# A change to a kernel

A Trainium2 kernel in raw Bass. Each change is traced through the code before it is run; then its result is given, and at the end why.

## The inputs

From the reference program:

~~~python
kernel_name = 'mk_gnn_preln_d4_gnn_r16_dd09b7'
~~~

The reference program's inputs, by name, type and shape:

~~~text
x: float32 [6250, 128]
src: int32 [106250]
dst: int32 [106250]
edge_type_500: int32 [106250]
L0_gnn_rel_emb: float32 [500, 128]
L0_gnn_W_neighbor: float32 [128, 128]
L0_gnn_loop_weight: float32 [128, 128]
L1_gnn_W_in: float32 [128, 256]
L1_gnn_b_in: float32 [256]
L1_gnn_router_W: float32 [3, 512, 8]
L1_gnn_router_b: float32 [3, 8]
L1_gnn_weak_W: float32 [3, 4, 256, 256]
L1_gnn_weak_b: float32 [3, 4, 256]
L1_gnn_strong_W1: float32 [3, 4, 256, 512]
L1_gnn_strong_b1: float32 [3, 4, 512]
L1_gnn_strong_W2: float32 [3, 4, 512, 256]
L1_gnn_strong_b2: float32 [3, 4, 256]
L1_gnn_conf_W: float32 [3, 256, 1]
L1_gnn_conf_b: float32 [3, 1]
L1_gnn_W_out: float32 [256, 128]
L1_gnn_b_out: float32 [128]
L2_gnn_W1: float32 [128, 128]
L2_gnn_b1: float32 [128]
L2_gnn_W2: float32 [128, 1]
L2_gnn_b2: float32 [1]
L2_gnn_W4: float32 [128, 128]
L2_gnn_b4: float32 [128]
L3_gnn_Wl: float32 [3, 128, 128]
L3_gnn_bl: float32 [3, 128]
L3_gnn_Wr: float32 [3, 128, 128]
~~~

## The kernel

This version passes the check below. Parts that the changes do not touch are left out, as marked.

~~~python
import concourse.bass as bass
from concourse import mybir
from contextlib import ExitStack, contextmanager
N = 6250
E = 106250
D = 128
H = 256
RELS = 500
NE = 8
NW = 4
P = 128
GROUP = 4
WIN = 64
RING = 16
# ... lines 15 to 21 stand in the diff
GCOLS = SETS * P
NB = -(-N // P) + 1
SPARE_BLOCK = NB - 1
NPAD = NB * P
SPARE = SPARE_BLOCK * P
# ... lines 27 to 29 left out
BIASES = 2 * NW * H
NODE_BLOCKS = NB - 1
TINY = 16
TINY_BLOCKS = NODE_BLOCKS * P // TINY
LANES = 3
FINE = 32
CHUNKS = 7
BLOCKS_PER_CHUNK = NODE_BLOCKS // CHUNKS
HALF_COLS = BLOCKS_PER_CHUNK * P // 2
BATCH = 7
# ... lines 40 to 42 left out
LANE_TARGETS = ((0, 11), (3, 16), (10, 16))
# ... lines 44 to 51 left out
B16 = mybir.dt.bfloat16
PARTS = 3
YH = 2 * D
# ... lines 55 to 59 left out
AX = mybir.AxisListType
@contextmanager
def phase(nc, bank, *names, pool_dmas=()):
    assert len(names) <= len(bank), len(names)
# ... lines 64 to 70 left out
def turns(eng, first, end):
    yield from range(first, end)
class Chain:
    def __init__(self, eng, sem):
        self.eng, self.sem, self.n = eng, sem, 0
# ... lines 76 to 79 left out
class Results:
    def __init__(self, sem, names):
        self.sem, self.names = sem, names.split()
        assert len(set(self.names)) == len(self.names)
    def at(self, name, i):
# ... lines 85 to 87 left out
class Maker:
    def __init__(self, eng, mine, i):
        self.eng, self.mine, self.i, self.next = eng, mine, i, 0
# ... lines 91 to 96 left out
    def need(self, results, name):
        self.eng.wait_ge(results.sem, results.at(name, self.i))
# ... lines 99 to 101 left out
        self.eng.nop(nofuse=True)
def gnn_kernel(nc, t, out):
    ctx = ExitStack()
    with ctx:
# ... lines 106 to 110 left out
        gathered = [ctx.enter_context(nc.semaphore(f"gathered{k}")) for k in range(RING)]
        for some in (bank, gathered):
# ... lines 113 to 121 left out
        rows256 = [dram(f"rows256_{k}", [NPAD, H]) for k in range(2)]
        parts128 = [dram(f"parts128_{k}", [NPAD, PARTS * D], B16) for k in range(2)]
        parts256 = [dram(f"parts256_{k}", [NPAD, PARTS * H], B16) for k in range(2)]
        rows_yh = dram("rows_yh", [NPAD, YH])
        parts_yb = dram("parts_yb", [NPAD, PARTS * D], B16)
# ... lines 127 to 152 left out
        zeros = sb("zeros", [P, P])
# ... lines 154 to 157 left out
        far = sb("far", [1, 3], I32)
# ... lines 159 to 162 left out
        def setup():
            with ExitStack() as tmp:
                ip = tmp.enter_context(psum("setup_ps", [P, 8, 512]))
                stage = acc[:, :, :].rearrange("p a n -> p (a n)")
                at = [0]
                def part(n, rows=P):
                    at[0] += n
                    return stage[0:rows, at[0] - n:at[0]]
# ... lines 171 to 176 left out
                basef = part(GCOLS, 1)
                minr = part(STEPS, 1)
# ... lines 179 to 190 left out
                with phase(nc, bank, "zeroed", "loaded", "filled", "pool_own", "consts", "own_s", "masked",
# ... lines 192 to 224 left out
                    def _(pool):
# ... lines 226 to 228 left out
                        nc.gpsimd.memset(zeros[:, :], 0.0)
# ... lines 230 to 235 left out
                        nc.gpsimd.iota(stepr, pattern=[[1, STEPS]], base=0, channel_multiplier=0,
# ... lines 237 to 252 left out
                    def _(dve):
# ... lines 254 to 259 left out
                        own(nc.vector.tensor_reduce(least, v, AX.X, ALU.min))
                        own(nc.vector.tensor_reduce(most, v, AX.X, ALU.max))
                        own(nc.vector.tensor_tensor(v, v, least.unsqueeze(2).to_broadcast([P, SETS, ROW]), ALU.subtract))
                        own(nc.vector.tensor_tensor(most, most, least, ALU.subtract))
                        own(nc.vector.tensor_reduce(span, most, AX.X, ALU.max))
                        dve.wait_ge(transposed, 1)
                        nc.vector.tensor_copy(wini, ip[0:SETS, 6, 0:P]).then_inc(spilled, 1)
                        for k, dst in ((0, src_idx), (1, rel), (2, types)):
                            for a in range(SETS):
                                own(nc.vector.tensor_copy(
                                    dst[:, a * ROW:(a + 1) * ROW].rearrange("p (g q) -> p q g", q=GROUP),
                                    ip[:, SETS * k + a, :].rearrange("p (q g) -> p q g", q=GROUP)))
                        own(nc.vector.tensor_reduce(morer, ip[0:1, 7, 0:P], AX.X, ALU.max))
                        own(nc.vector.tensor_copy(spani, morer))
                        own(nc.vector.tensor_scalar(more[0:1, 0:1], spani, WIN.bit_length() - 1, None,
                                                    ALU.logical_shift_right))
                        own(nc.vector.tensor_copy(mayber, more[0:1, 0:1]))
# ... lines 277 to 284 stand in the diff
                        own(nc.vector.tensor_reduce(lastr, touch, AX.X, ALU.max))
                        own(nc.vector.tensor_tensor(lastr, lastr, br, ALU.subtract))
                        own(nc.vector.tensor_tensor_scan(timer, lastr, lastr, 0.0, ALU.max, ALU.max))
                        own(nc.vector.tensor_tensor(timer, timer, br, ALU.add))
                        own(nc.vector.tensor_scalar(mayber, mayber, float(2 * STEPS), 1.0, ALU.mult, ALU.add))
                        own(nc.vector.tensor_scalar(timer, timer, mayber, None, ALU.add))
                        own(nc.vector.tensor_tensor(hit, timer.unsqueeze(1).to_broadcast([1, STEPS, NB]),
                                                    stepr.unsqueeze(2).to_broadcast([1, STEPS, NB]), ALU.is_equal))
                        own(nc.vector.tensor_reduce(tailr, hit.rearrange("o s b -> o (s b)"), AX.X, ALU.add))
                        own(nc.vector.tensor_copy(tail_start[0:1, :], tailr))
                        own(nc.vector.tensor_scalar(br, br, float(-SPARE_BLOCK), None, ALU.add))
                        own(nc.vector.tensor_tensor(hit, hit, br.unsqueeze(1).to_broadcast([1, STEPS, NB]), ALU.mult))
                        own(nc.vector.tensor_reduce(blockr, hit, AX.X, ALU.add))
                        nc.vector.tensor_scalar(step_block[0:1, :], blockr, float(SPARE_BLOCK), None, ALU.add)
# ... lines 299 to 311 left out
        def first_norm():
            with ExitStack() as tmp:
# ... lines 314 to 321 left out
                with phase(nc, bank, "own_s", "var_s", "root", "scaled", "h_done", "first", "second", "left", "third",
                           "stored") as (block, sems):
                    own_s, var_s, root, scaled, h_done, first, second, left, third, stored = sems
                    @block.vector
                    def _(dve):
# ... lines 327 to 343 left out
                        for q in range(parts):
                            some = slice(q * per, (q + 1) * per)
                            dve.wait_ge(first, q + 1)
                            nc.vector.tensor_tensor(r_nodes[:, some, :], h_nodes[:, some, :], cut[:, some, 0, :],
                                                    ALU.subtract).then_inc(left, 1)
                            dve.wait_ge(second, q + 1)
                            nc.vector.tensor_tensor(cut[:, some, 2, :], r_nodes[:, some, :], cut[:, some, 1, :],
                                                    ALU.subtract).then_inc(third, 1)
                    @block.scalar
                    def _(act):
# ... lines 354 to 356 left out
                        for q in range(parts):
                            with act.Fori(q * per, (q + 1) * per) as b:
                                one = bass.ds(b, 1)
                                nc.scalar.activation(h_nodes[:, one, :].rearrange("p b d -> p (b d)"),
                                                     x_nodes[:, one, :].rearrange("p b d -> p (b d)"),
                                                     ACT.Relu, bias=shift[:, one], scale=rstd[:, one]).then_inc(h_done, 1)
                            some = slice(q * per, (q + 1) * per)
                            act.wait_ge(h_done, per * (q + 1))
                            nc.scalar.copy(cut[:, some, 0, :], h_nodes[:, some, :]).then_inc(first, 1)
                            act.wait_ge(left, q + 1)
                            nc.scalar.copy(cut[:, some, 1, :], r_nodes[:, some, :]).then_inc(second, 1)
                    @block.sync
                    def _(sp):
                        for q in range(parts):
                            some = slice(q * per, (q + 1) * per)
                            nodes = slice(q * per * P, (q + 1) * per * P)
                            sp.wait_ge(h_done, per * (q + 1))
                            sp.dma_start(rows128[0][nodes, :].rearrange("(b p) d -> p b d", p=P),
                                         h_nodes[:, some, :]).then_inc(stored, 16)
                            sp.wait_ge(third, q + 1)
                            sp.dma_start(parts128[0][nodes, :].rearrange("(b p) d -> p b d", p=P),
                                         cut[:, some, :, :].rearrange("p b c d -> p b (c d)")).then_inc(stored, 16)
                        sp.wait_ge(stored, 32 * parts)
# ... lines 380 to 394 left out
        def next_round():
            with phase(nc, bank, "none") as (block, _sems):
                @block.vector
                def _(dve):
                    nc.vector.tensor_scalar(iota_row[:, :], iota_row[:, :], float(WIN), None, ALU.add)
                    nc.vector.tensor_scalar(iota_col[:, :], iota_col[:, :], float(WIN), None, ALU.add)
                    nc.vector.tensor_scalar(win[0:1, :], win[0:1, :], WIN, SPARE, ALU.add, ALU.min)
        def edge_pass(table, width, work, edge_net=None, prologue=None):
            first_round()
            n_sums = 2
            rounds = nc.values_load(more[0:1, 0:1], min_val=0, max_val=NPAD // WIN) + 1
            with ExitStack() as tmp:
                ring = tmp.enter_context(sbuf("ring", [P, RING, YH], FP) if edge_net
                                         else sbuf("ring", [P, RING, PARTS * width], B16))
                onehot = tmp.enter_context(sbuf("onehot", [P, 2, HALF, WIN], FP if edge_net else B16))
                idx = tmp.enter_context(sbuf("idx", [P, 2, HALF], I32))
                sums = tmp.enter_context(psum("sums", [P, 2, 512]))
                bufs = work.buffers(tmp)
# ... lines 413 to 415 left out
                if edge_net:
                    (w2, b2) = edge_net
                    onehot_t = tmp.enter_context(sbuf("onehot_t", [WIN, 2, HALF * P], B16))
                    relb = tmp.enter_context(sbuf("relb", [WIN, 2, HALF * P]))
                    ywin = tmp.enter_context(sbuf("ywin", [WIN, GROUPS, PARTS * D], B16))
# ... lines 421 to 425 left out
                    names += ["rel_loaded0", "rel_loaded1", "z_done", "net_own", "dot_done", "weight_done",
                              "weighted"] + [f"ywin_loaded{g}" for g in range(GROUPS)]
                def programs(block, sems, loop):
                    sem = dict(zip(names, sems))
                    tiles_done, added, finished = sem["tiles_done"], sem["added"], sem["finished"]
# ... lines 431 to 442 stand in the diff
                        def when_due(load):
                            return load if work.LATE and eng is not nc.sync else load()
                        def block_at(i):
                            return eng.value_load(step_block[0:1, bass.ds(i, 1)], min_val=0, max_val=SPARE_BLOCK)
                        if loop == "edges":
# ... lines 448 to 468 stand in the diff
                            work.credits(eng)
                            with eng.Fori(0, LAST + 1 - start) as i:
                                b = nc.s_assert_within(start + i, 0, LAST, skip_runtime_bounds_check_because="i ends at LAST")
                                for _ in work.part(eng, i, when_due(lambda: b), None):
                                    pass
                                if work.LATE:
                                    for _ in work.late_part(eng, i, b):
                                        pass
                    BANKS_FREE = 2
                    @block.gpsimd
# ... lines 479 to 485 stand in the diff
                                    pool.wait_ge(idx_ready, i * 2 + (h + 1))
                                pool.wait_ge(tiles_done, i * RING + (k + 1))
                                pool.nop(nofuse=True)
                                nc.gpsimd.indirect_dma_start(
                                    ring[:, k, :], None, table,
# ... lines 491 to 493 left out
                    def _(act):
# ... lines 495 to 497 left out
                        def load_targets(i, h):
                            act.dma_start(relb[:, h, :].rearrange("p (g j) -> p g j", j=ROW),
                                          rel_rows[bass.ds(i * GROUPS + h * 2, 2), :].unsqueeze(0).to_broadcast((WIN, 2, ROW))
                                          ).then_inc(sem[f"rel_loaded{h}"], 16)
                        def load_window(i, g):
                            w = act.value_load(win[0:1, bass.ds(i * GROUPS + g, 1)], min_val=0, max_val=SPARE)
                            act.wait_ge(tiles_done, i * RING + GROUP * (g + 1))
                            act.dma_start(ywin[:, g, :], parts_yb[bass.ds(w, WIN), :]).then_inc(sem[f"ywin_loaded{g}"], 16)
# ... lines 506 to 508 left out
                        def tile(i, k):
                            g, q = divmod(k, GROUP)
                            if k % HALF == stage_at:
# ... lines 512 to 514 left out
                                stage(i, k // HALF, (i + 1) * RING + k // HALF * HALF)
                            if edge_net and q == 0:
                                if g % 2 == 0:
                                    load_rel(i + 1, g // 2)
                                load_window(i + (g + 2) // GROUPS, (g + 2) % GROUPS)
                                act.wait_ge(sem["dot_done"], i * GROUPS + (g + 1))
# ... lines 521 to 524 left out
                                stage(0, h, h * HALF)
                            if edge_net:
                                for k in range(2):
                                    load_targets(0, k)
                                    load_window(0, k)
# ... lines 530 to 537 stand in the diff
                            prologue(sp, sem["small_loaded"], sem["large_loaded"], sem["down_loaded"])
                        over(sp, lambda i, k: None)
                    @block.vector
                    def _(dve):
                        def one_hots(i, h):
                            dve.wait_ge(tiles_done, i * RING + HALF * (h + 1))
                            cols = rel[:, bass.ds(i * RING + h * HALF, HALF)].unsqueeze(2).to_broadcast([P, HALF, WIN])
                            places = iota_row[:, :].unsqueeze(1).to_broadcast([P, HALF, WIN])
                            if edge_net:
                                dve.wait_ge(sem[f"rel_loaded{h}"], i * 16 + 16)
# ... lines 548 to 550 left out
                        def dots(i, g):
                            n = i * (2 * GROUPS) + 2 * g
                            k = g * GROUP
                            dve.wait_ge(sem["z_done"], i * GROUPS + (g + 1))
# ... lines 555 to 562 left out
                            nc.vector.tensor_reduce(dot[:, g % 2, :], hidden[:, :, :], AX.X,
                                                    ALU.add).then_inc(sem["dot_done"], 1)
                        def tile(i, k, ahead=True):
                            g, q = divmod(k, GROUP)
                            if edge_net and q == 0:
                                dve.wait_ge(sem["weight_done"], i * GROUPS + (g + 1))
                                dve.wait_ge(tiles_done, i * RING + GROUP * (g + 3))
# ... lines 570 to 577 left out
                            if edge_net and (ahead or g < GROUPS - 1):
                                dots(i + (g + 1) // GROUPS, (g + 1) % GROUPS)
                            w = dve.value_load(win[0:1, bass.ds(i * GROUPS + g, 1)], min_val=0, max_val=SPARE)
                            dve.wait_ge(tiles_done, i * RING + (GROUP * (g + 1) + RING))
                            dve.wait_ge(added, i * GROUPS + (g + 2))
# ... lines 583 to 600 left out
                    def _(pe):
                        def tile_sum(ap, lhs, rhs, first, last=False):
                            return nc.tensor.matmul(ap, lhs, rhs, start=first, stop=last, skip_group_check=True)
                        def hidden_net(i, k):
# ... lines 605 to 608 left out
                            if q == 0:
                                pe.wait_ge(sem[f"ywin_loaded{g}"], i * 16 + 16)
# ... lines 611 to 615 left out
                        def net_tile(i, k, ahead=True):
# ... lines 617 to 623 left out
                            pe.wait_ge(added, i * GROUPS + (g + 1))
                            pe.wait_ge(sem["weighted"], i * GROUPS + (g + 1))
# ... lines 626 to 630 left out
                        def tile(i, k):
# ... lines 632 to 634 left out
                            if q == 0:
                                pe.wait_ge(added, i * GROUPS + (g + 1))
# ... lines 637 to 649 left out
                        if loop == "edges":
                            pe.sem_inc(tiles_done, RING)
# ... lines 652 to 664 left out
        class Work:
# ... lines 666 to 689 left out
            def part(self, eng, i, b, added):
                for e, f in ((nc.tensor, self.on_pe), (nc.scalar, self.on_act), (nc.vector, self.on_dve), (nc.sync, self.on_sp)):
                    if e is eng:
                        if not self.LATE:
                            eng.wait_ge(self.sem["finished"], i + 1)
                        yield from f(eng, Maker(eng, self.results(eng)[0], i), i, b, added)
# ... lines 696 to 703 left out
            def loads(self, m, pairs):
                m.apart()
                for dst, src in pairs:
                    m.eng.dma_start(dst, src).then_inc(self.sem["block_in"], 16)
# ... lines 708 to 713 left out
            def stored(self, m, stores):
                m.apart()
                for dst, src in stores:
                    m.eng.dma_start(dst, src).then_inc(self.sem["block_out"], 16)
# ... lines 718 to 745 left out
        def rows_of(table, b, lo=0, hi=None):
            return table[bass.ds(b * P, P), lo:(hi or table.shape[1])]
        class Layer0(Work):
# ... lines 749 to 791 left out
            def on_dve(self, dve, m, i, b, added):
# ... lines 793 to 818 left out
                m.done("next_row", nc.vector.tensor_tensor(s["row"][:, :], p["pc"][:, 0:H], self.b_in, ALU.add), wait=True)
# ... lines 820 to 839 left out
        class Layer1(Work):
# ... lines 841 to 1042 left out
            def late_pe(self, pe, m, i, b, routed):
# ... lines 1044 to 1054 left out
                if routed:
                    pe.wait_ge(self.dve.sem, self.dve.at("logits_sb", i + 1))
# ... lines 1057 to 1222 left out
                def part(name, shape, dt=FP):
                    return tmp.enter_context(sbuf(name, shape, dt))
# ... lines 1225 to 1311 left out
        def cols_of(b):
            at = b % BLOCKS_PER_CHUNK * P
            return slice(at, at + P)
        def first_layer(block_base, column_of, places, begin, embp, wn, wl, w_in, b_in):
# ... lines 1316 to 1324 left out
            with ExitStack() as tmp:
                def part(name, shape, dt=FP):
                    return tmp.enter_context(sbuf(name, shape, dt))
# ... lines 1328 to 1334 left out
                far_f, bad = part("far_f", [1, 3]), part("bad", [1, 1])
# ... lines 1336 to 1339 left out
                spare = acc[:, :, :].rearrange("p a n -> p (a n)")[:, words:]
# ... lines 1341 to 1352 left out
                with phase(nc, bank, *names) as (block, sems):
# ... lines 1354 to 1371 left out
                    def _(sp):
                        def load_edges(b):
                            if b >= HELD:
                                sp.wait_ge(hot_done, BATCH * (b - HELD + 1))
                            for n in range(BATCH):
                                at = sp.value_load(begin[0:1, b * BATCH + n:b * BATCH + n + 1], min_val=0,
                                                   max_val=TCOLS * P - LANES * P)
                                sp.dma_start(held[:, b % HELD, n, :, :], codes[bass.ds(at, LANES * P), :]
                                             .rearrange("(j p) c -> p j c", p=P)).then_inc(sem[f"edges{b % HELD}"], 16)
                        def load_rows(h):
                            bs = blocks_of(h)
                            nodes = slice(bs[0] * P, (bs[-1] + 1) * P)
                            if h:
                                sp.wait_ge(by_pe.sem, by_pe.at("h2_t", h - 1))
                            sp.dma_start(h_in[:, 0:len(bs), :],
                                         rows128[0][nodes, :].rearrange("(b p) d -> p b d", p=P)).then_inc(sem["h_loaded"], 16)
                            if h:
                                sp.wait_ge(by_act.sem, by_act.at("h_row", h - 1))
# ... lines 1390 to 1392 left out
                        def store(h):
# ... lines 1394 to 1397 left out
                            sp.wait_ge(by_dve.sem, by_dve.at("rdeg_row", h))
                            sp.dma_start(rdeg_dram[:, h * HALF_COLS:(h + 1) * HALF_COLS], rdeg[:, :]).then_inc(rows_out, 16)
                            yield 9
                            sp.wait_ge(by_dve.sem, by_dve.at("new_x", h))
                            sp.dma_start(x_rows[nodes, :].rearrange("(b p) d -> p b d", p=P), x[:, 0:nb, :]).then_inc(rows_out, 16)
                            yield 19
                            sp.wait_ge(by_dve.sem, by_dve.at("row", h))
# ... lines 1405 to 1407 left out
                            sp.wait_ge(by_dve.sem, by_dve.at("cut2", h))
# ... lines 1409 to 1425 left out
                    def _(dve):
# ... lines 1427 to 1447 left out
                        def layer(h):
# ... lines 1449 to 1452 left out
                            at = h % 2 * HALF_COLS
# ... lines 1454 to 1462 left out
                            m.done("rdeg_row1", nc.vector.tensor_scalar(rdeg[:, :], deg[:, at:at + HALF_COLS], 1.0, None, ALU.max),
# ... lines 1464 to 1497 left out
                            for ps, lo in ((even_ps, 0), (odd_ps, 2)):
                                some = min(2, nb - lo)
                                ins = nc.vector.tensor_tensor(row[:, lo:lo + some, :],
                                                              ps[:, 0:some * H].rearrange("p (b d) -> p b d", d=H),
                                                              b_in.unsqueeze(1).to_broadcast([P, some, H]), ALU.add)
# ... lines 1503 to 1522 left out
                        nc.vector.tensor_reduce(total[:, :], tally[:, :], AX.X, ALU.add).then_inc(sem["summed"], 1)
                        dve.wait_ge(sem["totalled"], 1)
                        own = Chain(dve, sem["own_s"])
                        own(nc.vector.tensor_scalar(counts_hold[:, :], deg_ps[:, 0:1], float(E), None, ALU.is_equal))
# ... lines 1527 to 1533 stand in the diff
                    @block.tensor
                    def _(pe):
                        def sum_of(ap, lhs, rhs, first, last):
                            return nc.tensor.matmul(ap, lhs, rhs, start=first, stop=last, skip_group_check=True)
                        def window(w):
# ... lines 1539 to 1542 left out
                            def counts(j, lo, hi, first=False, last=False):
                                at = cut_at[j] - LANE_TARGETS[j][0] * NODE_BLOCKS
                                to = lo // (TINY // 2) * 512 + lo % (TINY // 2) * NODE_BLOCKS
                                return sum_of(counts_ps[:, k, to:to + (hi - lo) * NODE_BLOCKS],
                                              hot[:, k, j, 0:2, :].rearrange("p s c -> p (s c)"),
                                              hot_col[:, k, at + lo * NODE_BLOCKS:at + hi * NODE_BLOCKS], first, last)
# ... lines 1549 to 1557 left out
                        def product(h, i):
                            s = h % 2
                            if i < NODE_BLOCKS * PARTS:
                                b, c = divmod(i, PARTS)
                                return sum_of(agg_ps[:, 0:HALF_COLS], parts_in[:, b, c, :], sheets[s][:, b, :], i == 0, False)
                            i -= NODE_BLOCKS * PARTS
                            if i < REL_BLOCKS * PARTS:
                                m, c = divmod(i, PARTS)
# ... lines 1566 to 1607 left out
                        for g in range(halves + 2):
# ... lines 1609 to 1611 left out
                            for n in range(windows):
# ... lines 1613 to 1617 left out
                                if done == 0:
                                    pe.wait_ge(evicted, windows * (h + 1))
                                    if h:
                                        pe.wait_ge(by_act.sem, by_act.at("sums_in", h - 1))
                                upto = products * (n + 1 - PRODUCTS_FROM) // (windows - PRODUCTS_FROM)
                                if upto > products - REL_BLOCKS and h:
                                    pe.wait_ge(by_dve.sem, by_dve.at("deg1", h - 1))
# ... lines 1625 to 1632 left out
                    def _(act):
# ... lines 1634 to 1653 left out
                        def layer(h):
# ... lines 1655 to 1657 left out
                            at = h % 2 * HALF_COLS
# ... lines 1659 to 1662 left out
                            nc.scalar.copy(agg[:, at:at + HALF_COLS], agg_ps[:, 0:HALF_COLS])
                            m.done("sums_in", nc.scalar.copy(deg[:, at:at + HALF_COLS], deg_ps[:, 0:HALF_COLS]))
# ... lines 1665 to 1700 left out
        def far_sums(table, tmp, relations=None):
            ring = tmp.enter_context(sbuf("far_ring", [P, GROUP, PARTS * D], B16))
            hot = tmp.enter_context(sbuf("far_hot", [P, GROUP, WIN], B16))
            idx = tmp.enter_context(sbuf("far_idx", [P, 2, GROUP], I32))
            if relations is not None:
                rel_ring = tmp.enter_context(sbuf("far_rel", [P, GROUP, PARTS * D], B16))
                ones16 = tmp.enter_context(sbuf("far_ones", [P, P], B16))
            two = 1 if relations is None else 2
            with ExitStack() as own:
# ... lines 1710 to 1719 left out
                    @block.gpsimd
                    def _(pool):
                        nc.gpsimd.memset(acc[:, 0, :], 0.0)
                rounds = nc.values_load(far[0:1, 0:1], min_val=1, max_val=NPAD // WIN + 1)
                with nc.Fori(0, rounds):
# ... lines 1725 to 1731 stand in the diff
                            with act.Fori(0, steps(act)) as i:
                                act.wait_ge(added, i + 1)
                                act.nop(nofuse=True)
                                if relations is not None:
                                    nc.scalar.copy(idx[:, 1, :], types[:, bass.ds(i * GROUP, GROUP)])
                                nc.scalar.copy(idx[:, 0, :], src_idx[:, bass.ds(i * GROUP, GROUP)]).then_inc(idx_ready, 1)
                        @block.gpsimd
                        def _(pool):
                            with pool.Fori(0, steps(pool)) as i:
                                pool.wait_ge(idx_ready, i + 1)
                                for k in range(GROUP):
                                    pool.nop(nofuse=True)
                                    nc.gpsimd.indirect_dma_start(
                                        ring[:, k, :], None, table,
# ... lines 1746 to 1754 left out
                        def _(dve):
                            with dve.Fori(0, steps(dve)) as i:
# ... lines 1757 to 1760 left out
                                w = dve.value_load(win[0:1, bass.ds(i, 1)], min_val=0, max_val=SPARE)
# ... lines 1762 to 1784 left out
        def blocks_again(work):
            with ExitStack() as tmp:
                bufs = work.buffers(tmp)
                names = ["added", "finished", "block_in", "block_out", "pe_result", "act_result", "dve_result"]
                with phase(nc, bank, *names) as (block, sems):
                    work.bind(dict(zip(names, sems)), bufs, False)
                    def over(eng):
                        start = eng.value_load(far[0:1, 2:3], min_val=0, max_val=SPARE_BLOCK)
                        work.credits(eng)
                        with eng.Fori(0, SPARE_BLOCK + 1 - start) as i:
                            b = nc.s_assert_within(start + i, 0, SPARE_BLOCK,
                                                   skip_runtime_bounds_check_because="i ends at SPARE_BLOCK")
# ... lines 1797 to 1810 left out
        def dense_pass(l, w3, bufs):
# ... lines 1812 to 1822 left out
            with ExitStack() as tmp:
                ps = tmp.enter_context(psum("agg_ps", [P, 2, 512]))
                xt_ps, xw_ps, aw_ps, sq_ps = (tmp.enter_context(psum(n, [P, 512])) for n in ("xt_ps", "xw_ps", "aw_ps", "sq_ps"))
                with phase(nc, bank, *names) as (block, sems):
                    sem = dict(zip(names, sems))
                    @block.sync
                    def _(sp):
                        for k in range(UNITS):
                            some = slice(k * per, (k + 1) * per)
# ... lines 1832 to 1898 left out
                    def _(act):
                        for g in range(halves + 1):
                            h = g - 1
                            if g:
                                at = h % 2 * HALF_COLS
# ... lines 1904 to 1919 left out
                            if g:
# ... lines 1921 to 1924 left out
                                if last_layer:
                                    act.dma_start(out[nodes, :].rearrange("(b p) d -> p b d", p=P),
                                                  bufs["result"][:, h % 2, 0:len(bs), :]).then_inc(sem[f"stored{h % 2}"], 16)
                                else:
                                    act.dma_start(parts128[(l + 1) % 2][nodes, :].rearrange("(b p) d -> p b d", p=P),
                                                  nxt[:, bs[0]:bs[-1] + 1, :, :].rearrange("p b c d -> p b (c d)")
                                                  ).then_inc(sem[f"stored{h % 2}"], 16)
                        for k in range(2):
                            act.wait_ge(sem[f"stored{k}"], 8 * halves)
                    @block.vector
                    def _(dve):
                        own = Chain(dve, sem["own_s"])
                        for g in range(halves + 1):
                            h = g - 1
                            if g:
# ... lines 1940 to 1954 left out
                                for j in range(nb):
                                    step = nc.vector.scalar_tensor_tensor(out=r[:, j, :], in0=xw_ps[:, j * D:(j + 1) * D],
                                                                          scalar=m[:, 4 + j:5 + j], in1=w3[:, 2, :],
                                                                          op0=ALU.mult, op1=ALU.add)
                                step.then_inc(sem["xw_read"], 1)
                                dve.wait_ge(sem["xw_read"], h + 1)
                                for j in range(nb):
                                    step = nc.vector.scalar_tensor_tensor(out=u[:, j, :], in0=aw_ps[:, j * D:(j + 1) * D],
                                                                          scalar=m[:, j:j + 1], in1=r[:, j, :], op0=ALU.mult,
                                                                          op1=ALU.add)
                                step.then_inc(sem["aw_read"], 1)
                                dve.wait_ge(sem["aw_read"], h + 1)
                                if last_layer:
                                    for k in {b // per for b in bs}:
                                        dve.wait_ge(sem[f"x{k}"], 16)
                                    if h >= 2:
                                        dve.wait_ge(sem[f"stored{p}"], 16 * (h // 2))
# ... lines 1972 to 1981 left out
                            if g < halves:
                                at = g % 2 * HALF_COLS
                                node = g * HALF_COLS
                                dve.wait_ge(sem["multiplied"], UNITS * (g + 1))
                                nc.vector.scalar_tensor_tensor(out=agg[:, at:at + HALF_COLS], in0=ps[:, g % 2, 0:HALF_COLS],
                                                               scalar=counts_hold[:, :], in1=acc[:, 0, node:node + HALF_COLS],
                                                               op0=ALU.mult, op1=ALU.add).then_inc(sem["agg_in"], 1)
        def dense_layers(lay, w3):
            flat = big[:, :, :].rearrange("p a n -> p (a n)")
            words = NODE_BLOCKS * PARTS * D // 2
            parts = [flat[:, k * words:(k + 1) * words].bitcast(B16).rearrange("p (b c d) -> p b c d", c=PARTS, d=D)
# ... lines 1993 to 2005 left out
            for k, n in enumerate(("r", "u", "left")):
                at = 2 * words + k * 4 * D
                bufs[n] = flat[:, at:at + 4 * D].rearrange("p (b d) -> p b d", d=D)
            with phase(nc, bank, "stored") as (block, (stored,)):
# ... lines 2010 to 2013 left out
                def _(sp):
                    sp.dma_start(parts128[1][SPARE:NPAD, :], parts128[0][SPARE:NPAD, :]).then_inc(stored, 16)
                    sp.wait_ge(stored, 16)
# ... lines 2017 to 2020 left out
        def load(pairs):
            with phase(nc, bank, "loaded") as (block, (loaded,)):
                @block.sync
                def _(sp):
                    for dst, src in pairs:
                        sp.dma_start(dst, src).then_inc(loaded, 16)
                    sp.wait_ge(loaded, 16 * len(pairs))
        def relation_parts(wn, wl, w_in, b_in, embp):
            whole = (REL_BLOCKS - 1) * P
            with ExitStack() as tmp:
                emb, left = (tmp.enter_context(sbuf(n, [P, REL_BLOCKS, D])) for n in ("emb", "left"))
                with phase(nc, bank, "zeroed", "loaded", "own_s", "stored") as (block, (zeroed, loaded, own_s, stored)):
# ... lines 2033 to 2036 left out
                    def _(sp):
                        pairs = [(emb[:, 0:REL_BLOCKS - 1, :], t["L0_gnn_rel_emb"][0:whole, :].rearrange("(m p) d -> p m d", p=P)),
                                 (wn[:, :], t["L0_gnn_W_neighbor"]), (wl[:, :], t["L0_gnn_loop_weight"]),
                                 (w_in[:, :], t["L1_gnn_W_in"]), (b_in[:, :], bcast_vec(t["L1_gnn_b_in"]))]
                        for dst, src in pairs:
# ... lines 2042 to 2051 stand in the diff
                        dve.wait_ge(loaded, 16 * 6)
                        own(nc.vector.tensor_copy(embp[:, :, 0, :], emb[:, :, :]))
                        own(nc.vector.tensor_tensor(left[:, :, :], emb[:, :, :], embp[:, :, 0, :], ALU.subtract))
                        own(nc.vector.tensor_copy(embp[:, :, 1, :], left[:, :, :]))
                        own(nc.vector.tensor_tensor(embp[:, :, 2, :], left[:, :, :], embp[:, :, 1, :], ALU.subtract))
        def expert_tables(lay):
            w = {
# ... lines 2059 to 2064 left out
                "bias": lay.enter_context(sbuf("bias", [PARTS, BIASES], B16)),
                "ones3": lay.enter_context(sbuf("ones3", [PARTS, P], B16)),
# ... lines 2067 to 2069 left out
            with ExitStack() as tmp:
                raw, left = (tmp.enter_context(sbuf(n, [P, 3, cols])) for n in ("raw", "left"))
                cut = tmp.enter_context(sbuf("cut", [P, 3, PARTS, cols], B16))
# ... lines 2073 to 2099 left out
        def load_experts(l, w):
            def prologue(sp, small, large, down):
                count = {small: 0, large: 0, down: 0}
                def go(dst, src, sem=small):
                    sp.dma_start(dst, src).then_inc(sem, 16)
# ... lines 2105 to 2114 left out
                for k in range(2):
                    rows = slice(k * P, (k + 1) * P)
# ... lines 2117 to 2210 left out
~~~

## The check

Each version is built for the chip and then run in the instruction-level simulator with its race detector on. The run must end, and the outputs must be finite and agree with the reference within bounds. A version can fail by a data race, a semaphore race, a deadlock, NaN or inf, wrong values, a read of memory that it has not written, or a refusal by the build. The simulator fills memory that was never written with NaN and refuses most reads of bytes that still belong to an earlier tile.

## Change 1, to the kernel above

~~~diff
--- before.py
+++ after.py
@@ -15,7 +15,13 @@
 HALF = RING // 2
 GROUPS = RING // GROUP
 TILES = -(-E // P)
-STEPS = -(-TILES // RING)
+TURNS = -(-TILES // RING)
+PERIOD = (4, 4, 4, 5)
+PERIODS = 11
+STEP_GROUPS = (6,) + PERIOD * PERIODS + (4, 4, 4, 3)
+STEPS = len(STEP_GROUPS)
+FIRST_GROUP = [sum(STEP_GROUPS[:i]) for i in range(STEPS + 1)]
+assert FIRST_GROUP[STEPS] == TURNS * GROUPS
 ROW = GROUP * P
 SETS = -(-E // (ROW * P))
 TCOLS = SETS * P * GROUP
@@ -277,8 +283,15 @@
                         dve.wait_ge(moved, 32)
                         dve.wait_ge(consts, 1)
                         own(nc.vector.tensor_copy(basef, win_base[0:1, :]))
-                        own(nc.vector.tensor_reduce(minr, basef[:, 0:STEPS * GROUPS].rearrange("o (s g) -> o s g", g=GROUPS),
-                                                    AX.X, ALU.min))
+                        span_of = FIRST_GROUP[1 + len(PERIOD)] - FIRST_GROUP[1]
+                        steps_of = slice(1, 1 + len(PERIOD) * PERIODS)
+                        for r in range(len(PERIOD)):
+                            some = basef[:, FIRST_GROUP[1]:FIRST_GROUP[steps_of.stop]].rearrange("o (a g) -> o a g", g=span_of)
+                            at = FIRST_GROUP[1 + r] - FIRST_GROUP[1]
+                            own(nc.vector.tensor_reduce(minr[:, steps_of].rearrange("o (a r) -> o a r", r=len(PERIOD))[:, :, r],
+                                                        some[:, :, at:at + PERIOD[r]], AX.X, ALU.min))
+                        for i in (0, *range(steps_of.stop, STEPS)):
+                            own(nc.vector.tensor_reduce(minr[:, i:i + 1], basef[:, FIRST_GROUP[i]:FIRST_GROUP[i + 1]], AX.X, ALU.min))
                         own(nc.vector.tensor_tensor(touch, minr.unsqueeze(1).to_broadcast([1, NB, STEPS]),
                                                     endr.unsqueeze(2).to_broadcast([1, NB, STEPS]), ALU.is_le))
                         own(nc.vector.tensor_tensor(touch, touch, stepr.unsqueeze(1).to_broadcast([1, NB, STEPS]), ALU.mult))
@@ -431,12 +444,14 @@
                     idx_ready, onehot_ready = sem["idx_ready"], sem["onehot_ready"]
                     work.bind(sem, bufs, loop == "edges")
                     def over(eng, per_tile, per_tile_last=None):
-                        def step(i, works, per_tile=per_tile):
+                        def step(i, works):
                             due = [[w, 0] for w in works]
-                            for k in range(RING):
-                                per_tile(i, k)
+                            first, n = FIRST_GROUP[i] * GROUP, STEP_GROUPS[i] * GROUP
+                            for j in range(n):
+                                turn, k = divmod(first + j, RING)
+                                (per_tile_last if per_tile_last and turn == TURNS - 1 else per_tile)(turn, k)
                                 for one in due:
-                                    while one[1] <= k:
+                                    while one[1] < (j + 1) * RING // n:
                                         one[1] = next(one[0], RING)
                             for w, _ in due:
                                 assert next(w, None) is None, "all of a block's work has its place in the step"
@@ -448,21 +463,17 @@
                             work.credits(eng)
                             step(0, [])
                             if work.LATE:
-                                step(1, [work.part(eng, 0, when_due(lambda: block_at(1)), GROUPS + BANKS_FREE)])
+                                step(1, [work.part(eng, 0, when_due(lambda: block_at(1)), FIRST_GROUP[1] + BANKS_FREE)])
                                 for i in turns(eng, 2, STEPS):
                                     works = [work.late_part(eng, i - 2, block_at(i - 1) if eng is nc.sync else None, routed=True),
-                                             work.part(eng, i - 1, when_due(lambda: block_at(i)), i * GROUPS + BANKS_FREE)]
+                                             work.part(eng, i - 1, when_due(lambda: block_at(i)), FIRST_GROUP[i] + BANKS_FREE)]
                                     step(i, works[::-1] if eng is nc.sync else works)
                                 for _ in work.late_part(eng, STEPS - 2, block_at(STEPS - 1) if eng is nc.sync else None):
                                     pass
                             else:
-                                def full_step(i, per_tile):
+                                for i in turns(eng, 1, STEPS):
                                     b = None if eng is nc.tensor else when_due(lambda: block_at(i))
-                                    step(i, [work.part(eng, i - 1, b, i * GROUPS + BANKS_FREE)], per_tile)
-                                for i in turns(eng, 1, STEPS - (1 if per_tile_last else 0)):
-                                    full_step(i, per_tile)
-                                if per_tile_last:
-                                    full_step(STEPS - 1, per_tile_last)
+                                    step(i, [work.part(eng, i - 1, b, FIRST_GROUP[i] + BANKS_FREE)])
                             work.leave(eng, STEPS - 1)
                         else:
                             start = eng.value_load(tail_start[0:1, 0:1], min_val=0, max_val=LAST)
@@ -479,7 +490,7 @@
                     def _(pool):
                         if loop != "edges":
                             return
-                        for i in turns(pool, 0, STEPS):
+                        for i in turns(pool, 0, TURNS):
                             for k in range(RING):
                                 h, c = divmod(k, HALF)
                                 if c == 0:
@@ -530,8 +541,8 @@
                         over(act, tile)
                         if edge_net and loop == "edges":
                             for k in range(2):
-                                act.wait_ge(sem[f"rel_loaded{k}"], STEPS * 16 + 16)
-                                act.wait_ge(sem[f"ywin_loaded{k}"], STEPS * 16 + 16)
+                                act.wait_ge(sem[f"rel_loaded{k}"], TURNS * 16 + 16)
+                                act.wait_ge(sem[f"ywin_loaded{k}"], TURNS * 16 + 16)
                     @block.sync
                     def _(sp):
                         if prologue and loop == "edges":
@@ -1527,7 +1538,7 @@
                         own(nc.vector.tensor_scalar(far_off[:, :], counts_hold[:, :], FAR, None, ALU.mult))
                         own(nc.vector.tensor_scalar(bad[:, :], counts_hold[0:1, :], -1.0, 1.0, ALU.mult, ALU.add))
                         own(nc.vector.tensor_copy(far_f[:, 0:1], more[0:1, 0:1]))
-                        own(nc.vector.memset(far_f[:, 1:2], float(STEPS * GROUPS - 1)))
+                        own(nc.vector.memset(far_f[:, 1:2], float(TURNS * GROUPS - 1)))
                         own(nc.vector.tensor_scalar(far_f[:, 0:2], far_f[:, 0:2], bad[:, :], 1.0, ALU.mult, ALU.add))
                         own(nc.vector.tensor_scalar(far_f[:, 2:3], counts_hold[0:1, :], float(SPARE_BLOCK), None, ALU.mult))
                         own(nc.vector.tensor_copy(far[0:1, :], far_f[:, :]))
@@ -1725,7 +1736,7 @@
                     with phase(nc, bank, "idx_ready", "hot_ready", "summed", "added", pool_dmas=gathered) as (block, sems):
                         idx_ready, hot_ready, summed, added = sems
                         def steps(eng):
-                            return eng.value_load(far[0:1, 1:2], min_val=1, max_val=STEPS * GROUPS)
+                            return eng.value_load(far[0:1, 1:2], min_val=1, max_val=TURNS * GROUPS)
                         @block.scalar
                         def _(act):
                             act.sem_inc(added, 1)
@@ -2042,10 +2053,20 @@
                             sp.dma_start(dst, src).then_inc(loaded, 16)
                         sp.wait_ge(zeroed, 1)
                         sp.dma_start(emb[0:RELS - whole, REL_BLOCKS - 1, :], t["L0_gnn_rel_emb"][whole:RELS, :]).then_inc(loaded, 16)
+                        spare = []
+                        for table, width in ((rows256[1], H), (rows_yh, YH)):
+                            spare += [table[SPARE:NPAD, c:c + P] for c in range(0, width, P)]
+                        for dst in spare:
+                            sp.dma_start(dst, zeros[:, :]).then_inc(stored, 16)
+                        spare16 = []
+                        for table, width in ((parts256[1], PARTS * H), (parts_yb, PARTS * D)):
+                            spare16 += [table[SPARE:NPAD, c:c + P] for c in range(0, width, P)]
+                        for dst in spare16:
+                            sp.dma_start(dst, zeros[:, 0:P // 2].bitcast(B16)).then_inc(stored, 16)
                         sp.wait_ge(own_s, 4)
                         sp.dma_start(emb_rows.rearrange("(m p) d -> p m d", p=P),
                                      embp[:, :, :, :].rearrange("p m c d -> p m (c d)")).then_inc(stored, 16)
-                        sp.wait_ge(stored, 16)
+                        sp.wait_ge(stored, 16 * (1 + len(spare) + len(spare16)))
                     @block.vector
                     def _(dve):
                         own = Chain(dve, own_s)
~~~

### Trace

**Step 1. The hunks.**
1. Constants: `TURNS` takes the old meaning of `STEPS`; `STEP_GROUPS` and `FIRST_GROUP` cut the groups into uneven steps.
2. Setup on the vector engine: `minr` is reduced per uneven step from `basef`.
3. `over.step`: tiles are numbered across turns; the pacing of works is scaled; `per_tile_last` is chosen by turn.
4. Step loops: the `added` thresholds use `FIRST_GROUP[i]`; `full_step` goes.
5. Pool gather loop: `TURNS`.
6. Closing waits on `rel_loaded`, `ywin_loaded`: `TURNS`.
7. and 8. Far path: `far_f` and the bound of `steps`.
9. `relation_parts`: 13 DMAs of zeros into rows `SPARE:NPAD` of four tables, on `stored`.

**Step 2. Constants.** `TILES` = ceil(106250/128) = 831, `TURNS` = 52, so 208 groups. The sum is 6 + 11·17 + 15 = 208, and the assert holds. `STEPS` = 1 + 44 + 4 = 49. `FIRST_GROUP` runs 0, 6, 10, 14, 18, 23, ..., and `FIRST_GROUP[45]` = 193, then 197, 201, 205, 208. `NB` = 50, `SPARE_BLOCK` = 49, `SETS` = 2, `GCOLS` = 256, so 208 entries fit `basef`.

**Step 3. Are the reduction shapes legal?** `span_of` = 23 − 6 = 17, `steps_of` = slice(1, 45). `basef[:, 6:193]` has 187 = 11·17 columns. For r = 0..3, `at` is 0, 4, 8, 12 and the widths 4, 4, 4, 5 end at 17. Input [1, 11, width], output `minr[:, 1:45]` seen as [1, 11, 4] at r, that is [1, 11]. The remaining steps 0 and 45..48 reduce [1, 6], [1, 4], [1, 4], [1, 4], [1, 3] into single columns. Every one of the 49 columns is written, each through `own`, after the `own(tensor_copy(basef...))`. The Trainium skill says a same-engine read after write on VectorE needs a semaphore ("VectorE: DVE Perf Modes"); `own` is the chain the passing code uses for exactly that, though its body is left out. The local `at` sits in the vector function, while `part` uses the outer list, so no clobbering follows.

**Step 4. Which blocks get a step?** `timer` is the running maximum of last touch minus b, floored at 0, plus b, plus 1. So block b has time at least b + 1, strictly increasing. Steps 1..48 can hold blocks 0..47 at most. Block 48 is at 49 or later, never hit, and falls to the tail loop from `tail_start`. With more rounds, `mayber` adds 98 and nothing hits a step below 49; still sound. Blocks hold about 4.24 groups on average and a period averages 4.25; the cut changes how many are deferred.

Can a block be read while a later group still adds to it? A block with time i is not touched by any step at or after i, because `minr[s]` exceeds its end there. The threshold is `FIRST_GROUP[i] + BANKS_FREE`: the vector engine waits `added` at `i * GROUPS + (g + 2)` for group number n, so two credits precede, and the threshold means groups 0..`FIRST_GROUP[i]`−1 are added. For i = 1 that is 8, six groups; for i = 48, 207, groups 0..204. This matches the cut used for `minr`.

**Step 5. Tile numbering.** Step 0: first = 0, n = 24, giving turn 0 k 0..15, then turn 1 k 0..7. Step 1: first = 24, n = 16, turn 1 k 8..15 and turn 2 k 0..7. Step 4: 72..91. Step 48: first = 820, n = 12, turn 51 k 4..15. Every (turn, k) appears once and in order on each engine, so `tiles_done`, `dot_done` and bank parity see the former tile sequence. `per_tile_last` holds for turn 51, tiles 816..831, the former last step; its first group now lies in step 47.

In the LATE branch the old code ignored `per_tile_last`; now it applies. On the vector engine `ahead` matters only under `edge_net`. What PE passes stands in left-out lines 652 to 664, so that combination cannot be settled.

**Step 6. Pacing: is all work drained?** For n = 16 the test is `one[1] < j + 1`, the old `<= k`. At the last j, (j+1)·16//n = 16 for every n, so positions up to 15 run and the `assert` sees an end. For n = 20 the limit grows by at most one per tile. For n = 12 it runs 1, 2, 4, 5, 6, 8, 9, 10, 12, 13, 14, 16: positions 2 and 3 come after one tile, likewise 6/7, 10/11, 14/15.

**Step 7. Can that doubling deadlock?** With one work, all engines keep position order and tie each position to the same tile, so a tile's waits never need later work. With two works in LATE step 48, the order becomes late(2), late(3), part(2), part(3) instead of alternating. `late_pe` has `pe.wait_ge(self.dve.sem, self.dve.at("logits_sb", i + 1))`, a wait on the other work. If PE met that wait at position 3 while the feeding matmul of the part stood at position 2, PE would block itself. The yields of `late_pe` and of the part generators are left out, so the positions are not visible. This remains an open possibility, not a finding.

**Step 8. Tile waits against shifted steps.** Steps still start on group boundaries. The vector engine's `tiles_done` wait of `i * RING + (GROUP * (g + 1) + RING)` needs, after the credit `pe.sem_inc(tiles_done, RING)`, only group g itself. PE reaches those tiles before the work placed after them. `one_hots` for the next turn needs half h of the current turn if called there; its call is left out, but it depends on turns, not steps. No new tile-level cycle appears.

**Step 9. Gathers, closing waits and far path.** Pool issues 52 turns, as before. Window loads reach turn 52, g = 1, so each `ywin_loaded{k}` for k = 0, 1 gets 53 loads: 848 = 52·16 + 16. The far values stay 207 and 208. Keeping `STEPS` at any of these would have broken them, and each printed one is replaced. Uses of `STEPS` in left-out declarations cannot be checked.

**Step 10. The spare rows.** Formerly 51 step slots faced at most 49 node blocks, so an empty slot wrote block 49. Now 48 slots may all hold node blocks, and `act.dma_start(ywin[:, g, :], parts_yb[bass.ds(w, WIN), :])` allows w = `SPARE`, which would read unwritten rows. The new DMAs write `rows256[1]` (2 × 128 columns), `rows_yh` (2), `parts256[1]` (6) and `parts_yb` (3), covering widths 256, 256, 768, 384 exactly. The source `zeros[:, 0:64].bitcast(B16)` is [128, 128] of 16-bit zeros, shape and dtype matching; no cast, so the SP queue is allowed.

`stored` then counts 13 + 1 DMAs; the only wait is `16 * (1 + len(spare) + len(spare16))` = 224, the full total, so no partial count is trusted. The Trainium skill's DMA page asks for the full increment, and this meets it. `zeros` is filled by `nc.gpsimd.memset(zeros[:, :], 0.0)` in `setup`; that `setup` precedes `relation_parts` is in unseen lines, though `zeros` is a lasting buffer. No other printed access in that phase touches these tables.

**Step 11. Weighing.** No printed line gives a fault. The riskiest new access is reading the spare rows after they lose their regular writer; `for dst in spare: sp.dma_start(dst, zeros[:, :])`, the loop `for dst in spare16:` and the full wait close it. What remains is the doubled pacing in the 12-tile step and the LATE use of `per_tile_last`, both able to hang only through unseen positions. The forecast is a pass, with a hang as the next possibility.

Verdict before the run: it passes the check (chance of passing: 75 in 100).

### Result

The version passed the check. It also gave the right result on a Trainium2 chip.

## Why change 1 passed

A near version produced NaN or inf:

~~~text
NonfiniteError: parts_yb has 9600 nan elements, 39.0625%
~~~

From that version to this one:

~~~diff
--- before.py
+++ after.py
@@ -2054,8 +2054,18 @@
                         sp.wait_ge(zeroed, 1)
                         sp.dma_start(emb[0:RELS - whole, REL_BLOCKS - 1, :], t["L0_gnn_rel_emb"][whole:RELS, :]).then_inc(loaded, 16)
+                        spare = []
+                        for table, width in ((rows256[1], H), (rows_yh, YH)):
+                            spare += [table[SPARE:NPAD, c:c + P] for c in range(0, width, P)]
+                        for dst in spare:
+                            sp.dma_start(dst, zeros[:, :]).then_inc(stored, 16)
+                        spare16 = []
+                        for table, width in ((parts256[1], PARTS * H), (parts_yb, PARTS * D)):
+                            spare16 += [table[SPARE:NPAD, c:c + P] for c in range(0, width, P)]
+                        for dst in spare16:
+                            sp.dma_start(dst, zeros[:, 0:P // 2].bitcast(B16)).then_inc(stored, 16)
                         sp.wait_ge(own_s, 4)
                         sp.dma_start(emb_rows.rearrange("(m p) d -> p m d", p=P),
                                      embp[:, :, :, :].rearrange("p m c d -> p m (c d)")).then_inc(stored, 16)
-                        sp.wait_ge(stored, 16)
+                        sp.wait_ge(stored, 16 * (1 + len(spare) + len(spare16)))
                     @block.vector
                     def _(dve):
~~~

The easiest place to break is the spare block, rows 6272 to 6399 (`SPARE` to `NPAD`). Fewer step slots mean that nothing need write it any more. Before, 51 slots (steps 1 to 51) faced 49 node blocks, so at least two were empty and `blockr` plus `SPARE_BLOCK` sent them to block 49. Now steps 1 to 48 give 48 slots, and all can take node blocks.

The rows are still read: `ywin[:, g, :], parts_yb[bass.ds(w, WIN), :]` takes 64 rows from any base up to `SPARE`. The near version lacks the zero-filling DMAs and their longer wait, and stopped with 9600 NaN elements, 39.0625%, in `parts_yb`. A window has 64 × 384 = 24576 elements, and 9600 of them are 25 whole rows. The likely base is therefore 6233, a window of 39 written rows and 25 spare ones.

`for dst in spare16:` writes those rows, and `sp.wait_ge(stored, 16 * (1 + len(spare) + len(spare16)))` waits for all 14 DMAs, 224. The deciding rule comes from the task's check and the message: unwritten memory is NaN. That the full count means landed data is the DMA skill page's rule.

The trace in hindsight. The forecast was right. Step 10 decided it: it counted the slots, named `parts_yb` and checked the 13 zero writes. Step 10 reached the read through "allows w = `SPARE`"; that bound is printed, but the message's 25 of 64 rows point to a window that straddles `SPARE`, since a window at `SPARE` would be all NaN. Steps 5 and 7 left two doubts on left-out lines: `per_tile_last` in the LATE branch, and doubled positions in the 12-tile step. The pass settles that neither hangs or spoils the result here. Step 10's order of `setup` before `relation_parts`, also unseen, is borne out by the finite result.

To carry over. When a change to a schedule removes idle slots, check whether their writes to a spare block were the only ones, and whether a fixed-size window starting before that block still reads into it.
